# A change to a kernel

A Trainium2 kernel in raw Bass. Each change is traced through the code before it is run; then its result is given, and at the end why.

## The inputs

The reference program's inputs, by name, type and shape:

~~~text
x: float32 [4, 512, 512]
ctx_512: float32 [4, 512, 128]
L0_xattn_q_norm_w: float32 [512]
L0_xattn_k_norm_w: float32 [128]
L0_xattn_w_out: float32 [512, 512]
L0_ffn_W_router: float32 [512, 8]
L0_ffn_W_gate: float32 [512, 1376]
L0_ffn_W_up: float32 [512, 1376]
L0_ffn_W_down: float32 [1376, 512]
L0_ffn_sA_gate: float32 [512, 8]
L0_ffn_sB_gate: float32 [8, 1376]
L0_ffn_sA_up: float32 [512, 8]
L0_ffn_sB_up: float32 [8, 1376]
L0_ffn_sA_down: float32 [1376, 8]
L0_ffn_sB_down: float32 [8, 512]
L0_ffn_A_gate: float32 [8, 512, 8]
L0_ffn_B_gate: float32 [8, 8, 1376]
L0_ffn_A_up: float32 [8, 512, 8]
L0_ffn_B_up: float32 [8, 8, 1376]
L0_ffn_A_down: float32 [8, 1376, 8]
L0_ffn_B_down: float32 [8, 8, 512]
L0_ffn_expert_bias: float32 [8]
L1_xattn_W_k: float32 [128, 128]
L1_xattn_b_k: float32 [128]
L1_xattn_ln_gamma: float32 [512]
L1_xattn_ln_beta: float32 [512]
L1_ffn_router_w: float32 [64, 512]
L1_ffn_w_gate: float32 [64, 512, 192]
L1_ffn_w_up: float32 [64, 512, 192]
L1_ffn_w_down: float32 [64, 192, 512]
~~~

## The kernel

This version passes the check below. Parts that the changes do not touch are left out, as marked.

~~~python
import concourse.bass as bass
from concourse import mybir
F32 = mybir.dt.float32
F32R = mybir.dt.float32r
BF16 = mybir.dt.bfloat16
U32 = mybir.dt.uint32
ALU = mybir.AluOpType
ACT = mybir.ActivationFunctionType
AX = mybir.AxisListType.X
P = 128
B, T, C = 4, 512, 512
NT = T // P
KC = C // P
H, G = 16, 4
HPG = H // G
HD = C // H
CKV = G * HD
ROT = HD // 2
E0, R0 = 8, 8
LR = R0 * (E0 + 1)
# ... lines 21 to 28 stand in the diff
NTOK = B * T
ROWS = NTOK + P
HROW = C + E1
EPS_LN, EPS_RMS, EPS_SIM = 1e-5, 1e-5, 1e-6
class Chain:
    def __init__(self, engine, sem, per, base=0):
        self.engine, self.sem, self.per, self.base, self.n = engine, sem, per, base, 0
    def __call__(self, instruction):
        self.n += 1
        instruction.then_inc(self.sem, 1)
        self.engine.wait_ge(self.sem, self.base + self.n)
    def end(self):
        assert self.n == self.per, (self.sem, self.n, self.per)
def build(nc, x, ctx_in, w, out, hx):
    place = {"at": 16896}
    def sb(name, shape, dt=F32):
        size = 1
        for s in shape[1:]:
            size *= s
        size = -(-size * mybir.dt.size(dt) // 32) * 32
        t = nc.alloc_sbuf_tensor_at(name, shape, dt, offset=place["at"])
        place["at"] += size
        assert place["at"] <= 229344, (name, place["at"])
        return t
    def sem(name):
        return nc.alloc_semaphore(name)
    PS = nc.alloc_psum_tensor("PS", [P, 8 * 512], F32)
    def bank(i, a=0, b=512, parts=P):
        return PS[0:parts, i * 512 + a:i * 512 + b]
    ident = sb("ident", [P, P])
    identb = sb("identb", [P, P], BF16)
    mask_qk = sb("mask_qk", [P, P], BF16)
    mask_kq = sb("mask_kq", [P, P], BF16)
    zrow = sb("zrow", [1, 512], BF16)
# ... lines 63 to 69 stand in the diff
    blockmask = sb("blockmask", [P, NT, P])
    sel = sb("sel", [P, HPG, P], F32R)
    cosw = sb("cosw", [P, NT, C])
    sinw = sb("sinw", [P, NT, C])
# ... lines 74 to 127 left out
    WRAW = [sb(f"WRAW{s}", [P, WCOLS]) for s in range(2)]
    WHI = [sb(f"WHI{s}", [P, WCOLS], F32R) for s in range(2)]
    WLO = [sb(f"WLO{s}", [P, WCOLS], F32R) for s in range(2)]
    SIL = sb("SIL", [P, T])
    HID = sb("HID", [P, T])
# ... lines 133 to 136 left out
    LXH = sb("LXH", [LR, 2, T], F32R)
# ... lines 138 to 172 left out
    names = ("x_loaded ctx_loaded end_sp end_pool end_act end_dve end_pe alone_dve alone_pool alone_pe alone_sp "
             "qab_ready q_ready k_pre norm_in norm_out ctxT_ps ctxT_sb kv_ps kv_act kv_dve "
             "stack_ready stack_T stack_sb_a stack_sb_d v_ready s_ps s_max nm_ready mt_ps rm_ready "
# ... lines 176 to 186 stand in the diff
    scattered = sem("scattered")
    setup_loaded, setup_dve, setup_act, dummy_rows = (sem(n) for n in (
        "setup_loaded", "setup_dve", "setup_act", "dummy_rows"))
    n_loads = [0]
    with nc.Block() as block:
        @block.sync
        def _(sp):
            loads = [(ident, w["ident"]), (identb, w["identb"]), (mask_qk, w["mask_qk"]),
                     (mask_kq, w["mask_kq"]), (iota8, w["iota8"]), (dummy, w["dummy"]),
                     (revt, w["revt"]), (blockmask, w["blockmask"]), (sel_raw, w["sel"]),
                     (cq, w["cos_q"]), (sq, w["sin_q"]), (ck, w["cos_k"]), (sk, w["sin_k"]),
                     (wo_raw, w["wo"]), (ac_raw, w["acat"]), (bd_raw, w["bdown"]),
                     (wk, w["wk"]), (rw, w["rw"])]
            for dst, src in loads:
                n = len(src.shape)
                sp.dma_start(dst[(slice(None),) * n], src).then_inc(setup_loaded, 16)
            sp.dma_start(bk_col[:, :], w["bk"].rearrange("(p a) -> p a", a=1)).then_inc(setup_loaded, 16)
            for dst, src, n in ((bk_row, w["bk"], CKV), (gam, w["gamma"], T), (bet, w["beta"], T),
                                (ebias, w["ebias"], E0), (wq_bc, w["wq"], C), (wkn_bc, w["wkn"], CKV)):
                sp.dma_start(dst[:, :], bcast(src, n)).then_inc(setup_loaded, 16)
            n_loads[0] = len(loads) + 7
            sp.wait_ge(setup_dve, 3)
            sp.dma_start(hx[NTOK:ROWS, :], ZR[:, :]).then_inc(dummy_rows, 16)
            sp.dma_start(out[NTOK:ROWS, :], ZR[:, 0:C]).then_inc(dummy_rows, 16)
            sp.wait_ge(dummy_rows, 32)
        @block.vector
        def _(dve):
            step = Chain(dve, setup_dve, None)
# ... lines 215 to 220 stand in the diff
                                                     (cosk, sink, wkn_bc, ck, sk, G)):
                    def heads(ap, a, b):
                        return ap.rearrange("p (h d) -> p h d", h=nh)[:, :, a:b]
                    def table(ap, a, b):
                        return ap[:, t, a:b].unsqueeze(1).broadcast_to([P, nh, b - a])
                    step(dve.tensor_tensor(heads(tab_c[:, t, :], 0, HD), heads(wt[:, :], 0, HD),
                                           table(c_, 0, HD), ALU.mult))
                    step(dve.tensor_tensor(heads(tab_s[:, t, :], 0, ROT), heads(wt[:, :], ROT, HD),
                                           table(s_, 0, ROT), ALU.mult))
                    step(dve.tensor_tensor(heads(tab_s[:, t, :], ROT, HD), heads(wt[:, :], 0, ROT),
                                           table(s_, ROT, HD), ALU.mult))
            dve.wait_ge(setup_act, 4)
            step(dve.tensor_tensor(woL[:, :, :], wo_raw[:, :, :], woH[:, :, :], ALU.subtract))
            step(dve.tensor_tensor(acL[:, :, :], ac_raw[:, :, :], acH[:, :, :], ALU.subtract))
            step(dve.tensor_tensor(bdL[:, :], bd_raw[:, :], bdH[:, :], ALU.subtract))
        @block.gpsimd
        def _(pool):
            for name in S:
                if name not in BY_DMA:
                    pool.sem_inc(S[name], 1)
            for name in M:
                pool.sem_inc(M[name], 1)
        @block.scalar
        def _(act):
            act.wait_ge(setup_loaded, 16 * n_loads[0])
            for dst, src in ((woH, wo_raw), (acH, ac_raw), (sel, sel_raw)):
                act.activation(dst[:, :, :], src[:, :, :], ACT.Copy).then_inc(setup_act, 1)
            act.activation(bdH[:, :], bd_raw[:, :], ACT.Copy).then_inc(setup_act, 1)
    DVE_B, POOL_B, ACT_B, DVE_G, POOL_G = KSTEPS["dve"], KSTEPS["pool"], KSTEPS["act"], KSTEPS["g_dve"], KSTEPS["g_pool"]
    def batch_start(engine, b):
        for name in ("end_sp", "end_pool", "end_act", "end_dve", "end_pe"):
# ... lines 252 to 257 stand in the diff
            with sp.Fori(0, B) as b:
                batch_start(sp, b)
                alone(sp, "sp")
                sp.dma_start(CTX[:, :, :], rows(ctx_in[bass.ds(b * T, T), :], NT)).then_inc(S["ctx_loaded"], 16)
# ... lines 262 to 269 stand in the diff
                sp.dma_start(WRAW[1][:, :], w["ffn"][P:2 * P, :]).then_inc(w_loaded[1], 16)
                with sp.Fori(1, NF // 2) as i:
                    load_w(2 * i, 0)
                    load_w(2 * i + 1, 1)
                load_w(NF - 1, 0)
                sp.wait_ge(S["key_ready"], 1 + b + 1)
                alone(sp, "sp")
                sp.dma_start(rows(hx[bass.ds(b * T, T), :], NT), HN[:, :, :]).then_inc(S["hx_stored"], 16)
                sp.dma_start(rows(out[bass.ds(b * T, T), :], NT), X[:, :, :]).then_inc(S["out_stored"], 16)
                sp.wait_ge(S["hx_stored"], 16 * (b + 1))
                sp.wait_ge(S["out_stored"], 16 * (b + 1))
                sp.sem_inc(S["end_sp"], 1)
        @block.gpsimd
        def _(pool):
            step = Chain(pool, S["pool_step"], POOL_B)
            with pool.Fori(0, B) as b:
# ... lines 286 to 292 left out
                for t in range(NT):
                    pool.wait_ge(S["qab_ready"], 1 + NT * b + t + 1)
                    pool.tensor_tensor(QR[:, t, :], QA[:, t, :], QB[:, t, :], ALU.add).then_inc(S["q_ready"], 1)
# ... lines 296 to 299 left out
                with pool.Fori(0, G) as g:
# ... lines 301 to 308 left out
                    pool.tensor_tensor(ks[:, :, :, 1, :], kin, ks[:, :, :, 0, :], ALU.subtract).then_inc(S["stack_ready"], 1)
                    for n in range(HPG):
# ... lines 311 to 314 left out
                        pool.tensor_tensor(qs[:, :, 1, :, :], qin, qs[:, :, 0, :, :], ALU.subtract).then_inc(S["stack_ready"], 1)
# ... lines 316 to 319 left out
                    pool.tensor_copy(V5[:, :, 0:HD], CTX[:, :, bass.ds(g * HD, HD)]).then_inc(S["v_ready"], 1)
# ... lines 321 to 323 left out
                def hidden(f, slot):
                    pool.wait_ge(S["hid_ready"], 1 + b * NF + f + 1)
                    pool.wait_ge(S["dn_ps"], 1 + b * NF + f - 1)
                    hid_split(slot)
                def hid_split(slot):
                    alone(pool, "pool")
                    pool.tensor_copy(HH[slot][:, :], HID[:, :]).then_inc(S["hh_ready"], 1)
                def hidden_tail(f, slot):
                    pool.wait_ge(S["hh_ready"], 1 + b * NF + f + 1)
                    pool.tensor_tensor(HL[slot][:, :], HID[:, :], HH[slot][:, :], ALU.subtract).then_inc(S["hl_ready"], 1)
                pool.wait_ge(S["hid_ready"], 1 + b * NF + 1)
                pool.wait_ge(S["dn_ps"], 1 + b * NF)
# ... lines 336 to 348 left out
        def _(act):
            with act.Fori(0, B) as b:
                batch_start(act, b)
                act.wait_ge(S["ctxT_ps"], 1 + b + 1)
                act.activation(XN[:, 0, :], bank(0), ACT.Copy).then_inc(S["ctxT_sb"], 1)
                act.wait_ge(S["kv_ps"], 1 + b + 1)
                act.activation(KVT[:, :], bank(1), ACT.Identity, bias=bk_col[:, 0:1]).then_inc(S["kv_act"], 1)
                with act.Fori(0, G) as g:
                    gi = b * G + g
                    for i, (item, dst) in enumerate(((0, KST), (1, QST[0]), (3, QST[2]))):
                        act.wait_ge(S["stack_T"], 1 + 5 * gi + item + 1)
                        act.activation(dst[:, :], bank(item), ACT.Copy).then_inc(S["stack_sb_a"], 1)
                    for j in range(NT):
                        act.wait_ge(S["st_ps"], 1 + NT * gi + j + 1)
                        n = (NT - j) * P
                        if j == 0:
                            src = PS[:, 4 * 512:8 * 512].rearrange("p (n q) -> p n q", n=HPG)
                        elif j == 1:
                            src = PS[:, 0:4 * 512].rearrange("p (n q) -> p n q", n=HPG)[:, :, 0:n]
                        elif j == 2:
                            src = PS[:, 4 * 512:6 * 512].rearrange("p (n q) -> p n q", n=HPG)
                        else:
                            src = bank(6).rearrange("p (n q) -> p n q", n=HPG)
                        act.activation(PTj(j), src, ACT.Exp).then_inc(S["pt_ready"], 1)
                for t in range(NT):
                    act.wait_ge(S["oT_ps"], 1 + NT * b + t + 1)
                    act.activation(OTH[:, :, t * P:(t + 1) * P], bank(t).rearrange("p (k q) -> p k q", k=KC),
                                   ACT.Copy).then_inc(S["oT_hi"], 1)
                act.wait_ge(S["op_ps"], 1 + NT * (b + 1))
                for t in range(NT):
                    act.wait_ge(S["xT_ps"], 1 + NT * b + t + 1)
                    act.activation(XTH[:, :, t * P:(t + 1) * P], bank(t).rearrange("p (k q) -> p k q", k=KC),
# ... lines 381 to 409 stand in the diff
                    act.wait_ge(S["xT3_ps"], 1 + NT * b + t + 1)
                    act.activation(XTF[:, :, t * P:(t + 1) * P], bank(t).rearrange("p (k q) -> p k q", k=KC),
                                   ACT.Copy).then_inc(S["xT3_sb"], 1)
                act.wait_ge(S["o1_ps"], 1 + b + 1)
                act.activation(OT1[:, :], bank(4), ACT.Copy, scale=float(C) ** -0.5).then_inc(S["o1_sb"], 1)
# ... lines 415 to 418 left out
                for t in range(NT):
                    act.wait_ge(S["xT4_ps"], 1 + NT * b + t + 1)
                    act.activation(XTF[:, :, t * P:(t + 1) * P], bank(4 + t).rearrange("p (k q) -> p k q", k=KC),
                                   ACT.Copy).then_inc(S["xT4_sb"], 1)
# ... lines 423 to 427 left out
        def _(dve):
            step = Chain(dve, S["dve_step"], DVE_B)
            gstep = Chain(dve, S["g_dve"], DVE_G)
            with dve.Fori(0, B) as b:
                step.base, step.n = b * DVE_B, 0
                batch_start(dve, b)
                def sig(instruction, name, value):
                    instruction.then_inc(S[name], 1)
                    dve.wait_ge(S[name], 1 + value)
# ... lines 437 to 452 left out
                dve.wait_ge(S["ctx_loaded"], 16 * (b + 1))
# ... lines 454 to 459 left out
                dve.wait_ge(S["x_loaded"], 16 * (b + 1))
# ... lines 461 to 491 left out
                with dve.Fori(0, G) as g:
# ... lines 493 to 497 left out
                    for i, (t, lo) in enumerate(((3, 0), (2, 4), (1, 0), (0, 2))):
                        dve.wait_ge(S["s_ps"], 1 + NT * gi + i + 1)
                        n = (t + 1) * P
                        if t >= 2:
                            src = PS[:, lo * 512:(lo + 4) * 512].rearrange("p (n k) -> p n k", n=HPG)[:, :, 0:n]
                        else:
                            src = PS[:, lo * 512:lo * 512 + HPG * n].rearrange("p (n k) -> p n k", n=HPG)
# ... lines 505 to 576 left out
                for t in range(NT):
                    ins = dve.tensor_tensor(LG[:, t, :, :], PA[:, t, E0:PJ].rearrange("p (h r) -> p h r", h=2),
                                            WX[:, t, :].unsqueeze(1).broadcast_to([P, 2, LR]), ALU.mult)
                    if t < NT - 1:
# ... lines 581 to 610 stand in the diff
                dve.wait_ge(S["ld_hi"], 1 + b + 1)
                sig(dve.tensor_tensor(LDL[:, :], bank(3, parts=LR), LDH[:, :], ALU.subtract), "ld_lo", b + 1)
                for t in range(NT):
                    dve.wait_ge(S["ffn_ps"], 1 + NT * b + t + 1)
                    sig(dve.tensor_tensor(X[:, t, :], bank(4 + t), X[:, t, :], ALU.add), "x2_ready", NT * b + t + 1)
# ... lines 616 to 652 left out
                sig(dve.tensor_scalar(MK[:, :, :], SR[:, :, :], 0.0, None, ALU.is_lt), "mk_ready", b + 1)
                step(dve.tensor_tensor(SR[:, :, :], MK[:, :, :], SC[:, :, :], ALU.mult))
                step(dve.tensor_reduce(sm[2][:, :], SR[:, :, :], AX, ALU.add))
                step(dve.tensor_scalar(sm[3][:, :], sm[2][:, :], 1e-20, None, ALU.add))
                step(dve.reciprocal(sm[2][:, :], sm[3][:, :]))
# ... lines 658 to 664 stand in the diff
        @block.tensor
        def _(pe):
            def three(dst, a, b_, first, last, **kw):
                pe.matmul(dst, a[0], b_[0], start=first, stop=False, **kw)
                pe.matmul(dst, a[0], b_[1], start=False, stop=False, **kw)
                return pe.matmul(dst, a[1], b_[0], start=False, stop=last, **kw)
            with pe.Fori(0, B) as b:
                batch_start(pe, b)
                pe.wait_ge(S["ctx_loaded"], 16 * (b + 1))
# ... lines 674 to 686 left out
                with pe.Fori(0, G) as g:
# ... lines 688 to 723 left out
                    pe.transpose(bank(3, 0, P), NM2[:, :], ident[:, :]).then_inc(S["mt_ps"], 1)
# ... lines 725 to 764 left out
                for t in range(NT):
# ... lines 766 to 768 left out
                        mm = three(bank(4 + t // 2, (t % 2) * 256, (t % 2) * 256 + PJ),
                                   (XTH[:, k, sl], XTL[:, k, sl]), (acH[:, k, :], acL[:, k, :]), k == 0, k == KC - 1)
                    if t % 2:
# ... lines 772 to 778 stand in the diff
                            c0 = k * 2 * P + h * P
                            three(bank(bk), (hi[:, c0:c0 + P], lo[:, c0:c0 + P]), (XTH[:, k, :], XTL[:, k, :]),
                                  k == 0, False)
                        c0 = WBG + h * P
                        three(bank(bk), (hi[0:LR, c0:c0 + P], lo[0:LR, c0:c0 + P]), (LXH[:, h, :], LXL[:, h, :]),
# ... lines 784 to 789 stand in the diff
                        three(bank(2, t * LR, (t + 1) * LR), (HH[slot][:, sl], HL[slot][:, sl]),
                              (hi[:, WAD:WAD + LR], lo[:, WAD:WAD + LR]), False, False, skip_group_check=True)
                        mm = three(bank(4 + t), (HH[slot][:, sl], HL[slot][:, sl]),
                                   (hi[:, WD:WD + C], lo[:, WD:WD + C]), False, False, skip_group_check=True)
                    mm.then_inc(S["dn_ps"], 1)
                pe.wait_ge(S["lg_ready"], 1 + b + 1)
                for h in range(2):
                    for t in range(NT):
                        mm = pe.transpose(bank(6 + h, t * P, (t + 1) * P, parts=LR), LG[:, t, h, :], ident[:, :])
                    mm.then_inc(S["lx_ps"], 1)
# ... lines 800 to 804 left out
                alone(pe, "pe")
                with pe.Fori(0, NF // 2) as i:
                    for d in (1, 2):
                        gate_up(2 * i + d, d % 2)
# ... lines 809 to 814 stand in the diff
                    mm = three(bank(2, t * LR, (t + 1) * LR), (HH[slot][:, sl], HL[slot][:, sl]),
                               (hi[:, WAD:WAD + LR], lo[:, WAD:WAD + LR]), False, True, skip_group_check=True)
                mm.then_inc(S["ha_ps"], 1)
# ... lines 818 to 821 left out
                mm.then_inc(S["dn_ps"], 1)
# ... lines 823 to 856 left out
                alone(pe, "pe")
                for t in range(NT):
                    mm = pe.transpose(bank(1, t * P, (t + 1) * P, parts=E1), MK[:, t, :], ident[:, :])
                mm.then_inc(S["mk_ps"], 1)
# ... lines 861 to 913 stand in the diff
            def load(e, s):
                sp.dma_start(W1[s][:, :, :], w["w1"][bass.ds(e * P, P), :].rearrange(
                    "p (k f) -> p k f", k=KC)).then_inc(w1_loaded[s], 16)
                sp.dma_start(W2[s][:, :, :], w["w2"][bass.ds(e * FH, FH), :].rearrange(
                    "p (h c) -> p h c", h=2)).then_inc(w2_loaded[s], 16)
            for s in range(NW):
                load(s, s)
            with sp.Fori(1, E1 // NW) as i:
                for s in range(NW):
                    sp.wait_ge(M["y_ps"], 1 + i * NW + s + 1 - NW)
                    alone(sp, "sp")
                    sp.wait_ge(w1_loaded[s], 16 * i)
                    sp.wait_ge(w2_loaded[s], 16 * i)
                    alone(sp, "sp")
# ... lines 928 to 938 stand in the diff
                                        ).then_inc(gathered[s], 16)
            def scatter(e, s, first=False):
                if not first:
                    pool.wait_ge(scattered, 16 * e)
                    alone(pool, "pool")
                pool.sem_inc(M["added"], 1)
# ... lines 945 to 1038 stand in the diff
    c = {}
    c["ident"] = np.eye(P, dtype=np.float32)
    bf = mybir.dt.np(BF16)
    c["identb"] = np.eye(P).astype(bf)
# ... lines 1043 to 1047 left out
    c["revt"] = np.tile(2 * NTOK - np.arange(NTOK, dtype=np.float32), (E1, 1))
# ... lines 1049 to 1112 left out
~~~

## The check

Each version is built for the chip and then run in the instruction-level simulator with its race detector on. The run must end, and the outputs must be finite and agree with the reference within bounds. A version can fail by a data race, a semaphore race, a deadlock, NaN or inf, wrong values, a read of memory that it has not written, or a refusal by the build. The simulator fills memory that was never written with NaN and refuses most reads of bytes that still belong to an earlier tile.

## Change 1, to the kernel above

~~~diff
--- before.py
+++ after.py
@@ -21,8 +21,9 @@
 DFF = 1376
 NF = -(-DFF // P)
 PJ = E0 + 2 * LR
-WG, WU, WD = 0, P, KC * 2 * P
-WBG, WBU, WAD = WD + C, WD + C + P, WD + C + 2 * P
+WBG = KC * 2 * P
+WBU, WD = WBG + P, WBG + 2 * P
+WAD = WD + C
 WCOLS = WAD + LR
 E1, K1, F1, CAP = 64, 8, 192, 128
 FH = F1 // 2
@@ -63,7 +64,9 @@
     iota8 = sb("iota8", [P, E0])
     dummy = sb("dummy", [P, 1])
     revt = sb("revt", [E1, NTOK])
-    KEY = sb("KEY", [E1, NTOK])
+    KEYS = [sb(f"KEYS{i}", [E1, CAP + T]) for i in range(2)]
+    LST = sb("LST", [E1, CAP])
+    next8 = sb("next8", [E1, 8])
     mhalf = sb("mhalf", [P, 8])
     IDX = sb("IDX", [P, E1], U32)
     part3_base = place["at"]
@@ -176,11 +179,11 @@
              "st_ps pt_ready pv_ps o_ready "
              "oT_ps oT_hi oT_lo op_ps x1_ready "
              "xn_ready xT_ps xT_hi xT_lo pj_ps pa_ready sig_ready lg_ready lx_ps lx_hi lx_lo "
-             "w_hi w_lo gate_ps up_ps sil_ready hid_ready hh_ready hl_ready dn_ps ha_ps "
+             "wg_hi wg_lo wd_hi wd_lo gate_ps up_ps sil_ready hid_ready hh_ready hl_ready dn_ps ha_ps "
              "ld_ready ld_ps ld_hi ld_lo ffn_ps x2_ready "
              "xn3_ready xT3_ps xT3_sb o1_ps o1_sb sim_ps y_ready e_ready x3_ready "
              "xn4_ready xT4_ps xT4_sb lgt_ps lgt_max lgt_exp mk_ready mk_ps key_ready "
-             "hx_stored out_stored dve_step pool_step g_dve g_pool").split()
+             "hx_stored out_stored dve_step pool_step g_dve g_pool list_dve").split()
     S = {n: sem(n) for n in names}
     w_loaded = [sem("w_loaded0"), sem("w_loaded1")]
     M = {n: sem("m_" + n) for n in ("idx xgt_ps xgt_sb gu_ps sil wc hm hmt_ps hmt_sb y_ps y_sb added".split())}
@@ -215,6 +218,8 @@
             step(dve.memset(ZR[:, :], 0.0))
             step(dve.memset(zrow[:, :], 0.0))
             step(dve.memset(mhalf[:, :], -0.5))
+            step(dve.memset(LST[:, :], 0.0))
+            step(dve.memset(KEYS[0][:, CAP:CAP + T], 0.0))
             dve.wait_ge(setup_loaded, 16 * n_loads[0])
             for t in range(NT):
                 for tab_c, tab_s, wt, c_, s_, nh in ((cosw, sinw, wq_bc, cq, sq, H),
@@ -252,6 +257,16 @@
             engine.wait_ge(S[name], 1 + b)
     def alone(engine, name):
         engine.sem_inc(S["alone_" + name], 1)
+    def list_round(dve, n, c):
+        step = Chain(dve, S["list_dve"], 6, n * 6)
+        for h in range(2):
+            src, dst = KEYS[h], KEYS[1 - h]
+            alone(dve, "dve")
+            step(dve.max(next8[:, :], src[:, :]))
+            alone(dve, "dve")
+            step(dve.match_replace(dst[:, :], next8[:, :], src[:, :], -1.0))
+            step(dve.tensor_copy(LST[:, bass.ds(16 * c + 8 * h, 8)], next8[:, :]))
+        step.end()
     with nc.Block() as block:
         @block.sync
         def _(sp):
@@ -262,8 +277,10 @@
                 sp.dma_start(XIN[:, :, :], rows(x[bass.ds(b * T, T), :], NT)).then_inc(S["x_loaded"], 16)
                 sp.wait_ge(S["x1_ready"], 1 + NT * (b + 1))
                 def load_w(f, slot):
-                    sp.wait_ge(S["w_hi"], 1 + b * NF + f - 1)
-                    sp.wait_ge(S["w_lo"], 1 + b * NF + f - 1)
+                    sp.wait_ge(S["wg_hi"], 1 + b * NF + f - 1)
+                    sp.wait_ge(S["wg_lo"], 1 + b * NF + f - 1)
+                    sp.wait_ge(S["wd_hi"], 1 + b * NF + f - 1)
+                    sp.wait_ge(S["wd_lo"], 1 + b * NF + f - 1)
                     alone(sp, "sp")
                     sp.dma_start(WRAW[slot][:, :], w["ffn"][bass.ds(f * P, P), :]).then_inc(w_loaded[slot], 16)
                 sp.dma_start(WRAW[0][:, :], w["ffn"][0:P, :]).then_inc(w_loaded[0], 16)
@@ -381,29 +398,34 @@
                                    ACT.Copy).then_inc(S["xT_hi"], 1)
                 act.wait_ge(S["pa_ready"], 1 + b + 1)
                 act.activation(r8[0][:, :, :], PA[:, :, 0:E0], ACT.Exp, scale=-1.0).then_inc(S["sig_ready"], 1)
-                def whi(f, slot, loads):
+                N0, N1 = NF // 2 + 1, NF // 2
+                def wg_hi(f, slot, loads):
                     act.wait_ge(w_loaded[slot], 16 * loads)
-                    act.activation(WHI[slot][:, :], WRAW[slot][:, :], ACT.Copy).then_inc(S["w_hi"], 1)
-                N0, N1 = NF // 2 + 1, NF // 2
-                whi(0, 0, b * N0 + 1)
-                for h in range(2):
-                    act.wait_ge(S["lx_ps"], 1 + 2 * b + h + 1)
-                    act.activation(LXH[:, h, :], bank(6 + h, parts=LR), ACT.Copy).then_inc(S["lx_hi"], 1)
-                whi(1, 1, b * N1 + 1)
+                    act.activation(WHI[slot][:, 0:WD], WRAW[slot][:, 0:WD], ACT.Copy).then_inc(S["wg_hi"], 1)
+                def wd_hi(slot):
+                    act.activation(WHI[slot][:, WD:WCOLS], WRAW[slot][:, WD:WCOLS], ACT.Copy).then_inc(S["wd_hi"], 1)
                 def silu(f):
                     act.wait_ge(S["gate_ps"], 1 + b * NF + f + 1)
                     act.wait_ge(S["hid_ready"], 1 + b * NF + f)
                     act.activation(SIL[:, :], bank(0), ACT.Silu).then_inc(S["sil_ready"], 1)
-                silu(0)
+                def chunk(f, slot, next_loads):
+                    if next_loads is not None:
+                        act.wait_ge(S["up_ps"], 1 + b * NF + f)
+                        wg_hi(f + 1, 1 - slot, next_loads)
+                    if not (isinstance(f, int) and f < 2):
+                        act.wait_ge(S["dn_ps"], 1 + b * NF + f - 1)
+                    wd_hi(slot)
+                    silu(f)
+                wg_hi(0, 0, b * N0 + 1)
+                for h in range(2):
+                    act.wait_ge(S["lx_ps"], 1 + 2 * b + h + 1)
+                    act.activation(LXH[:, h, :], bank(6 + h, parts=LR), ACT.Copy).then_inc(S["lx_hi"], 1)
+                chunk(0, 0, b * N1 + 1)
                 with act.Fori(0, NF // 2 - 1) as i:
                     for d in (1, 2):
-                        act.wait_ge(S["dn_ps"], 1 + b * NF + 2 * i + d)
-                        whi(None, (d + 1) % 2, (b * N0 + i + 2) if d == 1 else (b * N1 + i + 2))
-                        silu(2 * i + d)
-                act.wait_ge(S["dn_ps"], 1 + b * NF + NF - 2)
-                whi(None, 0, (b + 1) * N0)
-                silu(NF - 2)
-                silu(NF - 1)
+                        chunk(2 * i + d, d % 2, (b * N0 + i + 2) if d == 1 else (b * N1 + i + 2))
+                chunk(NF - 2, 1, (b + 1) * N0)
+                chunk(NF - 1, 0, None)
                 act.wait_ge(S["ld_ps"], 1 + b + 1)
                 act.activation(LDH[:, :], bank(3, parts=LR), ACT.Copy).then_inc(S["ld_hi"], 1)
                 for t in range(NT):
@@ -581,30 +603,32 @@
                         step(ins)
                     else:
                         sig(ins, "lg_ready", b + 1)
-                def wlo(n, slot):
-                    dve.wait_ge(S["w_hi"], 1 + b * NF + n + 1)
-                    sig(dve.tensor_tensor(WLO[slot][:, :], WRAW[slot][:, :], WHI[slot][:, :], ALU.subtract),
-                        "w_lo", b * NF + n + 1)
-                def hid(n):
-                    dve.wait_ge(S["sil_ready"], 1 + b * NF + n + 1)
-                    dve.wait_ge(S["up_ps"], 1 + b * NF + n + 1)
-                    dve.wait_ge(S["hl_ready"], 1 + b * NF + n)
-                    sig(dve.tensor_tensor(HID[:, :], SIL[:, :], bank(1), ALU.mult), "hid_ready", b * NF + n + 1)
-                wlo(0, 0)
+                def w_rest(n, slot, a, z, hi, lo):
+                    dve.wait_ge(S[hi], 1 + b * NF + n + 1)
+                    sig(dve.tensor_tensor(WLO[slot][:, a:z], WRAW[slot][:, a:z], WHI[slot][:, a:z], ALU.subtract),
+                        lo, b * NF + n + 1)
+                def chunk(f, slot, last=False):
+                    if not last:
+                        w_rest(f + 1, 1 - slot, 0, WD, "wg_hi", "wg_lo")
+                    w_rest(f, slot, WD, WCOLS, "wd_hi", "wd_lo")
+                    dve.wait_ge(S["sil_ready"], 1 + b * NF + f + 1)
+                    dve.wait_ge(S["up_ps"], 1 + b * NF + f + 1)
+                    dve.wait_ge(S["hl_ready"], 1 + b * NF + f)
+                    sig(dve.tensor_tensor(HID[:, :], SIL[:, :], bank(1), ALU.mult), "hid_ready", b * NF + f + 1)
+                w_rest(0, 0, 0, WD, "wg_hi", "wg_lo")
                 for h in range(2):
                     dve.wait_ge(S["lx_hi"], 1 + 2 * b + h + 1)
                     sig(dve.tensor_tensor(LXL[:, h, :], bank(6 + h, parts=LR), LXH[:, h, :], ALU.subtract),
                         "lx_lo", 2 * b + h + 1)
-                wlo(1, 1)
-                hid(0)
+                step(dve.tensor_copy(KEYS[0][:, 0:CAP], LST[:, :]))
+                chunk(0, 0)
                 alone(dve, "dve")
                 with dve.Fori(0, NF // 2 - 1) as i:
                     for d in (1, 2):
-                        wlo(2 * i + d + 1, (d + 1) % 2)
-                        hid(2 * i + d)
-                wlo(NF - 1, 0)
-                hid(NF - 2)
-                hid(NF - 1)
+                        chunk(2 * i + d, d % 2)
+                        list_round(dve, (NF // 2 - 1) * 2 * b + 2 * i + d - 1, 2 * i + d - 1)
+                chunk(NF - 2, 1)
+                chunk(NF - 1, 0, last=True)
                 dve.wait_ge(S["ha_ps"], 1 + b + 1)
                 sig(dve.tensor_tensor(LG[:, :, 0, :], bank(2, 0, NT * LR).rearrange("p (t r) -> p t r", t=NT),
                                       WX[:, :, :], ALU.mult), "ld_ready", b + 1)
@@ -658,7 +682,7 @@
                 step(dve.tensor_tensor(HN[:, :, C:HROW], SR[:, :, :],
                                        sm[2][:, :].unsqueeze(2).broadcast_to([P, NT, E1]), ALU.mult))
                 dve.wait_ge(S["mk_ps"], 1 + b + 1)
-                sig(dve.tensor_tensor(KEY[:, bass.ds(b * T, T)], bank(1, parts=E1), revt[:, bass.ds(b * T, T)],
+                sig(dve.tensor_tensor(KEYS[0][:, CAP:CAP + T], bank(1, parts=E1), revt[:, bass.ds(b * T, T)],
                                       ALU.mult), "key_ready", b + 1)
                 dve.sem_inc(S["end_dve"], 1)
             step.end()
@@ -772,7 +796,7 @@
                         mm.then_inc(S["pj_ps"], 1)
                 def gate_up(f, slot):
                     hi, lo = WHI[slot], WLO[slot]
-                    pe.wait_ge(S["w_lo"], 1 + b * NF + f + 1)
+                    pe.wait_ge(S["wg_lo"], 1 + b * NF + f + 1)
                     for h, (bk, free, done) in enumerate(((0, "sil_ready", "gate_ps"), (1, "hid_ready", "up_ps"))):
                         pe.wait_ge(S[free], 1 + b * NF + f)
                         for k in range(KC):
@@ -784,6 +808,7 @@
                               False, True).then_inc(S[done], 1)
                 def down(f, slot):
                     hi, lo = WHI[slot], WLO[slot]
+                    pe.wait_ge(S["wd_lo"], 1 + b * NF + f + 1)
                     pe.wait_ge(S["hl_ready"], 1 + b * NF + f + 1)
                     for t in range(NT):
                         sl = slice(t * P, (t + 1) * P)
@@ -809,6 +834,7 @@
                         down(2 * i + d - 1, (d + 1) % 2)
                 slot = (NF - 1) % 2
                 hi, lo = WHI[slot], WLO[slot]
+                pe.wait_ge(S["wd_lo"], 1 + b * NF + NF)
                 pe.wait_ge(S["hl_ready"], 1 + b * NF + NF)
                 for t in range(NT):
                     sl = slice(t * P, (t + 1) * P)
@@ -861,53 +887,33 @@
                 pe.wait_ge(S["key_ready"], 1 + b + 1)
                 pe.sem_inc(S["end_pe"], 1)
     place["at"] = part3_base
-    LST = sb("LST", [E1, CAP])
-    KEY2 = sb("KEY2", [E1, NTOK])
-    next8 = [sb(f"next8_{h}", [E1, 8]) for h in range(2)]
     LT = sb("LT", [P, E1])
     lv = sb("lv", [P, E1])
-    list_step, list_ready, list_ps = sem("list_step"), sem("list_ready"), sem("list_ps")
-    W1 = [sb(f"W1_{s}", [P, KC, 2 * F1]) for s in range(4)]
-    W2 = [sb(f"W2_{s}", [FH, 2, C]) for s in range(4)]
-    with nc.Block() as block:
-        @block.vector
-        def _(dve):
-            with dve.Fori(0, CAP // 16) as i:
-                step = Chain(dve, list_step, 6, i * 6)
-                for h, (src, dst) in enumerate(((KEY, KEY2), (KEY2, KEY))):
-                    step(dve.max(next8[h][:, :], src[:, :]))
-                    alone(dve, "dve")
-                    step(dve.match_replace(dst[:, :], next8[h][:, :], src[:, :], -1.0))
-                    step(dve.tensor_copy(LST[:, bass.ds(i * 16 + 8 * h, 8)], next8[h][:, :]))
-                    alone(dve, "dve")
-                step.end()
-            done = CAP // 16 * 6
-            dve.memset(lv[:, :], 0.0).then_inc(list_ready, 1)
-            dve.wait_ge(list_ps, 1)
-            dve.wait_ge(list_ready, 1)
-            step = Chain(dve, list_step, 5, done)
-            lt = bank(0, 0, E1)
-            step(dve.tensor_scalar(lv[:, :], lt, 0.0, None, ALU.is_gt))
-            step(dve.tensor_scalar(LT[:, :], lt, -1.0, float(2 * NTOK), ALU.mult, ALU.add))
-            step(dve.tensor_scalar(LT[:, :], LT[:, :], dummy[:, 0:1], None, ALU.subtract))
-            step(dve.tensor_tensor(LT[:, :], LT[:, :], lv[:, :], ALU.mult))
-            step(dve.tensor_scalar(IDX[:, :], LT[:, :], dummy[:, 0:1], None, ALU.add))
-        @block.tensor
-        def _(pe):
-            pe.wait_ge(list_ready, 1)
-            pe.transpose(bank(0, 0, E1), LST[:, :], ident[0:E1, 0:E1]).then_inc(list_ps, 1)
-    IDX1 = [sb(f"IDX1_{s}", [P, 1], U32) for s in range(4)]
-    XG = [sb(f"XG{s}", [P, HROW]) for s in range(4)]
+    NW, NX = 8, 8
+    W1 = [sb(f"W1_{s}", [P, KC, 2 * F1]) for s in range(NW)]
+    W2 = [sb(f"W2_{s}", [FH, 2, C]) for s in range(NW)]
+    IDX1 = [sb(f"IDX1_{s}", [P, 1], U32) for s in range(NX)]
+    XG = [sb(f"XG{s}", [P, HROW]) for s in range(NX)]
     XGT = [sb(f"XGT{s}", [P, KC, P]) for s in range(2)]
     WC = [sb(f"WC{s}", [P, 1]) for s in range(2)]
     SL = [sb(f"SL{s}", [P, F1]) for s in range(2)]
     HM = [sb(f"HM{s}", [P, F1]) for s in range(2)]
     HMT = [sb(f"HMT{s}", [FH, 2, P]) for s in range(2)]
-    YE = [sb(f"YE{s}", [P, C]) for s in range(2)]
-    w1_loaded = [sem(f"w1_loaded{s}") for s in range(4)]
-    w2_loaded = [sem(f"w2_loaded{s}") for s in range(4)]
-    gathered = [sem(f"gathered{s}") for s in range(4)]
-    NW = 4
+    YE = [sb(f"YE{s}", [P, C]) for s in range(4)]
+    lst_ready, lst_ps, idx_ready = sem("lst_ready"), sem("lst_ps"), sem("idx_ready")
+    w1_loaded = [sem(f"w1_loaded{s}") for s in range(NW)]
+    w2_loaded = [sem(f"w2_loaded{s}") for s in range(NW)]
+    gathered = [sem(f"gathered{s}") for s in range(NX)]
+    AHEAD = 4
+    def experts(engine, body, start, stop):
+        rounds = (stop - start) // NW
+        def call(i, d):
+            body((i * NW + start + d), (start + d) % NW, i + (start + d) // NW)
+        with engine.Fori(0, rounds) as i:
+            for d in range(NW):
+                call(i, d)
+        for e in range(start + rounds * NW, stop):
+            body(e, e % NW, e // NW)
     with nc.Block() as block:
         @block.sync
         def _(sp):
@@ -928,11 +934,10 @@
                     load(i * NW + s, s)
         @block.gpsimd
         def _(pool):
-            def gather(e, s, ahead):
+            def gather(e, s):
                 alone(pool, "pool")
                 pool.tensor_copy(IDX1[s][:, :], IDX[:, bass.ds(e, 1)]).then_inc(M["idx"], 1)
-            def start_gather(n, s):
-                pool.wait_ge(M["idx"], 1 + n)
+                pool.wait_ge(M["idx"], 1 + e + 1)
                 alone(pool, "pool")
                 pool.indirect_dma_start(out=XG[s][:, :], out_offset=None, in_=hx,
                                         in_offset=bass.IndirectOffsetOnAxis(ap=IDX1[s][:, 0:1], axis=0),
@@ -945,94 +950,140 @@
                 pool.wait_ge(M["y_sb"], 1 + e + 1)
                 alone(pool, "pool")
                 pool.indirect_dma_start(out=out, out_offset=bass.IndirectOffsetOnAxis(ap=IDX1[s][:, 0:1], axis=0),
-                                        in_=YE[s % 2][:, :], in_offset=None, compute_op=ALU.add,
+                                        in_=YE[s % 4][:, :], in_offset=None, compute_op=ALU.add,
                                         ).then_inc(scattered, 16)
-            def expert(e, s, first=False, last=False):
-                if not last:
-                    ahead = (s + 2) % NW
-                    pool.wait_ge(M["hm"], 1 + e)
-                    if not first:
-                        pool.wait_ge(scattered, 16 * e)
-                    gather(e + 2, ahead, None)
-                    start_gather(e + 3, ahead)
-                scatter(e, s, first)
-            for s in range(2):
-                gather(s, s, 0)
-                start_gather(s + 1, s)
-            for s in range(NW):
-                expert(s, s, first=(s == 0))
+            def expert(e, s, r):
+                scatter(e, s)
+                pool.wait_ge(M["hm"], 1 + e + AHEAD - NX + 1)
+                gather(e + AHEAD, (s + AHEAD) % NX)
+            pool.wait_ge(idx_ready, 1)
+            for e in range(AHEAD):
+                gather(e, e)
+            for e in range(AHEAD):
+                scatter(e, e, first=(e == 0))
+                gather(e + AHEAD, e + AHEAD)
             alone(pool, "pool")
-            with pool.Fori(1, E1 // NW - 1) as i:
-                for s in range(NW):
-                    expert(i * NW + s, s)
-            for s in range(NW):
-                expert(E1 - NW + s, s, last=(s >= 2))
+            experts(pool, expert, AHEAD, E1 - AHEAD)
+            for e in range(E1 - AHEAD, E1):
+                scatter(e, e % NX)
             pool.wait_ge(scattered, 16 * E1)
         @block.tensor
         def _(pe):
-            with pe.Fori(0, E1 // NW) as i:
-                for s in range(NW):
-                    e = i * NW + s
-                    u = s % 2
-                    pe.wait_ge(gathered[s], 16 * (i + 1))
-                    pe.wait_ge(M["xgt_sb"], 1 + e)
-                    for k in range(KC):
-                        mm = pe.transpose(bank(u, k * P, (k + 1) * P), XG[s][:, k * P:(k + 1) * P], ident[:, :])
-                    mm.then_inc(M["xgt_ps"], 1)
-                    pe.wait_ge(w1_loaded[s], 16 * (i + 1))
-                    pe.wait_ge(M["xgt_sb"], 1 + e + 1)
-                    pe.wait_ge(M["hm"], 1 + e)
-                    for k in range(KC):
-                        mm = pe.matmul(bank(2 + u, 0, 2 * F1), XGT[u][:, k, :], W1[s][:, k, :], start=(k == 0),
-                                       stop=(k == KC - 1))
-                    mm.then_inc(M["gu_ps"], 1)
-                    pe.wait_ge(M["hm"], 1 + e + 1)
-                    for h in range(2):
-                        mm = pe.transpose(bank(4 + u, h * P, (h + 1) * P, parts=FH), HM[u][:, h * FH:(h + 1) * FH],
-                                          ident[:, :])
-                    mm.then_inc(M["hmt_ps"], 1)
-                    pe.wait_ge(w2_loaded[s], 16 * (i + 1))
-                    pe.wait_ge(M["hmt_sb"], 1 + e + 1)
-                    pe.wait_ge(M["y_sb"], 1 + e)
-                    for h in range(2):
-                        mm = pe.matmul(bank(6 + u), HMT[u][:, h, :], W2[s][:, h, :], start=(h == 0), stop=(h == 1))
-                    mm.then_inc(M["y_ps"], 1)
+            def rows_T(e, s, r):
+                pe.wait_ge(gathered[s], 16 * (r + 1))
+                pe.wait_ge(M["xgt_sb"], 1 + e - 1 if not isinstance(e, int) or e > 1 else 1)
+                for k in range(KC):
+                    mm = pe.transpose(bank(s % 2, k * P, (k + 1) * P), XG[s][:, k * P:(k + 1) * P], ident[:, :])
+                mm.then_inc(M["xgt_ps"], 1)
+            def gate_up(e, s, r):
+                pe.wait_ge(w1_loaded[s], 16 * (r + 1))
+                pe.wait_ge(M["xgt_sb"], 1 + e + 1)
+                pe.wait_ge(M["hm"], 1 + e - 1 if not isinstance(e, int) or e > 1 else 1)
+                for k in range(KC):
+                    mm = pe.matmul(bank(2 + s % 2, 0, 2 * F1), XGT[s % 2][:, k, :], W1[s][:, k, :], start=(k == 0),
+                                   stop=(k == KC - 1))
+                mm.then_inc(M["gu_ps"], 1)
+            def hidden_T(e, s):
+                pe.wait_ge(M["hm"], 1 + e + 1)
+                pe.wait_ge(M["hmt_sb"], 1 + e)
+                for h in range(2):
+                    mm = pe.transpose(bank(4 + s % 2, h * P, (h + 1) * P, parts=FH), HM[s % 2][:, h * FH:(h + 1) * FH],
+                                      ident[:, :])
+                mm.then_inc(M["hmt_ps"], 1)
+            def down(e, s, r):
+                pe.wait_ge(w2_loaded[s], 16 * (r + 1))
+                pe.wait_ge(M["hmt_sb"], 1 + e + 1)
+                pe.wait_ge(M["y_sb"], 1 + e)
+                for h in range(2):
+                    mm = pe.matmul(bank(6 + s % 2), HMT[s % 2][:, h, :], W2[s][:, h, :], start=(h == 0), stop=(h == 1))
+                mm.then_inc(M["y_ps"], 1)
+            pe.wait_ge(lst_ready, 2)
+            pe.transpose(bank(0, 0, E1), LST[:, :], ident[0:E1, 0:E1]).then_inc(lst_ps, 1)
+            pe.wait_ge(idx_ready, 1)
+            rows_T(0, 0, 0)
+            gate_up(0, 0, 0)
+            rows_T(1, 1, 0)
+            def expert(e, s, r):
+                last = isinstance(e, int) and e == E1 - 1
+                gate_up(e, s, r)
+                hidden_T(e - 1, (s - 1) % NW)
+                if not last:
+                    rows_T(e + 1, (s + 1) % NW, r + (s + 1) // NW)
+                down(e - 1, (s - 1) % NW, r if s else r - 1)
+            experts(pe, expert, 1, E1)
+            hidden_T(E1 - 1, NW - 1)
+            down(E1 - 1, NW - 1, E1 // NW - 1)
         @block.scalar
         def _(act):
-            with act.Fori(0, E1 // NW) as i:
-                for s in range(NW):
-                    e = i * NW + s
-                    u = s % 2
-                    act.wait_ge(M["xgt_ps"], 1 + e + 1)
-                    act.wait_ge(M["gu_ps"], 1 + e)
-                    act.activation(XGT[u][:, :, :], bank(u).rearrange("p (k q) -> p k q", k=KC),
-                                   ACT.Copy).then_inc(M["xgt_sb"], 1)
-                    act.wait_ge(M["gu_ps"], 1 + e + 1)
-                    act.wait_ge(M["hm"], 1 + e)
-                    act.activation(SL[u][:, :], bank(2 + u, 0, F1), ACT.Silu).then_inc(M["sil"], 1)
-                    act.wait_ge(M["y_ps"], 1 + e + 1)
-                    act.wait_ge(M["added"], 1 + e)
-                    act.activation(YE[u][:, :], bank(6 + u), ACT.Copy).then_inc(M["y_sb"], 1)
+            def rows_T(e, u):
+                act.wait_ge(M["xgt_ps"], 1 + e + 1)
+                act.wait_ge(M["gu_ps"], 1 + e - 1 if not isinstance(e, int) or e > 1 else 1)
+                act.activation(XGT[u][:, :, :], bank(u).rearrange("p (k q) -> p k q", k=KC),
+                               ACT.Copy).then_inc(M["xgt_sb"], 1)
+            def silu(e, u):
+                act.wait_ge(M["gu_ps"], 1 + e + 1)
+                act.wait_ge(M["hm"], 1 + e - 1 if not isinstance(e, int) or e > 1 else 1)
+                act.activation(SL[u][:, :], bank(2 + u, 0, F1), ACT.Silu).then_inc(M["sil"], 1)
+            def down(e, s):
+                act.wait_ge(M["y_ps"], 1 + e + 1)
+                if not isinstance(e, int) or e > 3:
+                    act.wait_ge(M["added"], 1 + e - 3)
+                act.activation(YE[s % 4][:, :], bank(6 + s % 2), ACT.Copy).then_inc(M["y_sb"], 1)
+            rows_T(0, 0)
+            silu(0, 0)
+            rows_T(1, 1)
+            def expert(e, s, r):
+                silu(e, s % 2)
+                if not (isinstance(e, int) and e == E1 - 1):
+                    rows_T(e + 1, (s + 1) % 2)
+                down(e - 1, (s - 1) % NW)
+            for e in range(1, 5):
+                expert(e, e, 0)
+            experts(act, expert, 5, E1)
+            down(E1 - 1, NW - 1)
         @block.vector
         def _(dve):
-            with dve.Fori(0, E1 // NW) as i:
-                for s in range(NW):
-                    e = i * NW + s
-                    u = s % 2
-                    dve.wait_ge(gathered[s], 16 * (i + 1))
-                    dve.wait_ge(M["hmt_ps"], 1 + e)
-                    dve.tensor_copy(WC[u][:, :], XG[s][:, bass.ds(C + e, 1)]).then_inc(M["wc"], 1)
-                    dve.wait_ge(M["wc"], 1 + e + 1)
-                    dve.wait_ge(M["sil"], 1 + e + 1)
-                    dve.scalar_tensor_tensor(out=HM[u][:, :], in0=SL[u][:, :], scalar=WC[u][:, 0:1],
-                                             in1=bank(2 + u, F1, 2 * F1), op0=ALU.mult,
-                                             op1=ALU.mult).then_inc(M["hm"], 1)
-                    dve.wait_ge(M["hmt_ps"], 1 + e + 1)
-                    dve.wait_ge(M["y_ps"], 1 + e)
-                    dve.tensor_copy(HMT[u][:, :, :], bank(4 + u, 0, 2 * P, parts=FH).rearrange(
-                        "p (h q) -> p h q", h=2)).then_inc(M["hmt_sb"], 1)
-BY_DMA = {"x_loaded", "ctx_loaded", "hx_stored", "out_stored", "dve_step", "g_dve", "g_pool"}
-KSTEPS = {"dve": 152, "pool": 0, "act": 0, "g_dve": 5, "g_pool": 6}
+            dve.tensor_copy(KEYS[0][:, 0:CAP], LST[:, :]).then_inc(lst_ready, 1)
+            dve.wait_ge(lst_ready, 1)
+            done = B * (NF // 2 - 1) * 2
+            alone(dve, "dve")
+            with dve.Fori(0, CAP // 16) as i:
+                list_round(dve, done + i, i)
+            dve.wait_ge(S["list_dve"], 6 * (done + CAP // 16))
+            dve.memset(lv[:, :], 0.0).then_inc(lst_ready, 1)
+            dve.wait_ge(lst_ps, 1)
+            dve.wait_ge(lst_ready, 2)
+            step = Chain(dve, S["list_dve"], 4, 6 * (done + CAP // 16))
+            lt = bank(0, 0, E1)
+            step(dve.tensor_scalar(lv[:, :], lt, 0.0, None, ALU.is_gt))
+            step(dve.tensor_scalar(LT[:, :], lt, -1.0, float(2 * NTOK), ALU.mult, ALU.add))
+            step(dve.tensor_scalar(LT[:, :], LT[:, :], dummy[:, 0:1], None, ALU.subtract))
+            step(dve.tensor_tensor(LT[:, :], LT[:, :], lv[:, :], ALU.mult))
+            dve.tensor_scalar(IDX[:, :], LT[:, :], dummy[:, 0:1], None, ALU.add).then_inc(idx_ready, 1)
+            def gated(e, s, r):
+                u = s % 2
+                dve.wait_ge(M["hm"], 1 + e - 1 if not isinstance(e, int) or e > 1 else 1)
+                dve.tensor_copy(WC[u][:, :], XG[s][:, bass.ds(C + e, 1)]).then_inc(M["wc"], 1)
+                dve.wait_ge(M["wc"], 1 + e + 1)
+                dve.wait_ge(M["sil"], 1 + e + 1)
+                dve.scalar_tensor_tensor(out=HM[u][:, :], in0=SL[u][:, :], scalar=WC[u][:, 0:1],
+                                         in1=bank(2 + u, F1, 2 * F1), op0=ALU.mult,
+                                         op1=ALU.mult).then_inc(M["hm"], 1)
+            def hidden_T(e, u):
+                dve.wait_ge(M["hmt_ps"], 1 + e + 1)
+                dve.wait_ge(M["y_ps"], 1 + e - 1 if not isinstance(e, int) or e > 1 else 1)
+                dve.tensor_copy(HMT[u][:, :, :], bank(4 + u, 0, 2 * P, parts=FH).rearrange(
+                    "p (h q) -> p h q", h=2)).then_inc(M["hmt_sb"], 1)
+            dve.wait_ge(gathered[0], 16)
+            gated(0, 0, 0)
+            def expert(e, s, r):
+                hidden_T(e - 1, (s - 1) % 2)
+                dve.wait_ge(gathered[s], 16 * (r + 1))
+                gated(e, s, r)
+            experts(dve, expert, 1, E1)
+            hidden_T(E1 - 1, 1)
+BY_DMA = {"x_loaded", "ctx_loaded", "hx_stored", "out_stored", "dve_step", "g_dve", "g_pool", "list_dve"}
+KSTEPS = {"dve": 153, "pool": 0, "act": 0, "g_dve": 5, "g_pool": 6}
 def shape_constants():
     import numpy as np
     p = np.arange(P)
~~~

### Trace

1. Hunks in order.
 - Constants: weight columns become WBG=1024, WBU=1152, WD=1280, WAD=1792, WCOLS=1864.
 - SBUF: KEY gives way to KEYS[0..1] [64,640], LST and next8.
 - Semaphores: w_hi/w_lo become wg_*/wd_*; list_dve is new.
 - Setup: two memsets are added. `list_round` is new.
 - SP `load_w` has four waits. Act and DVE FFN chunks split the gate and down columns. The KEYS target changes. PE waits on wg_lo and wd_lo.
 - The list block merges into the expert block: NW=NX=8, YE has 4 slots, gathers run 4 ahead, PE is software-pipelined.
 - KSTEPS dve is 153.

2. Space. KEY was 8192 B; the new set is 2·2560+512+32 = 5664 B. In part 3, W1 is 8·6144, W2 8·4096, XG 8·2304, YE 4·2048, with about 8 KiB more: near 117 KB from a base near 33 KB. That is far below 229344. The left-out host packing of `w["ffn"]` cannot be checked against the new columns.

3. List algorithm. NF=11, so a batch runs 4·2=8 rounds of 16 = 128 = CAP. Batch b merges the keys of b-1 (zeros for b=0), and the last block runs `CAP // 16` = 8 rounds for batch 3. Earlier tokens have larger keys, and merging the top 128 equals the global top 128. KEYS[1] is fully written by `match_replace` before `max` reads it. LST and `KEYS[0][:, CAP:CAP + T]` are memset in setup, and the LST copy writes the rest of KEYS[0] before the rounds. No fresh bytes are read.

4. List counters. `Chain(dve, S["list_dve"], 6, n * 6)` with n = 8b+2i+d-1 gives 0..7, 8..15, up to 31; the last block continues at 32..39. list_dve is in BY_DMA, so it has no initial 1, and the chain's base is exact. `step.end()` sees 6. The main chain gains one `step` (the LST copy), 152 to 153.

5. Could the gate half of WHI/WLO be overwritten too soon? Chunk f writes slot 1-slot for f+1 after `up_ps >= 1+b*NF+f`, so gate_up(f-1), the last reader, is done; it had itself waited for wg_lo. The down half waits `dn_ps >= 1+b*NF+f-1`, so down(f-2) is done. For f=0 the batch barrier covers. For f=9, the next is slot 0 with (b+1)·6 loads, which is chunk 10. Act's count for chunk 2 is b·6+2, also right.

6. WRAW: load(f) needs wg_hi, wg_lo, wd_hi, wd_lo ≥ 1+bNF+f-1, so chunks 0..f-2 are consumed. Any cycle? Act's wg_hi(f+1) needs load(f+1), which needs wd_lo(f-1), finished in DVE's chunk(f-1). wd_hi(f) needs down(f-2), which PE runs before gate_up(f). No cycle closes. The inlined last down waits `wd_lo >= 1+bNF+NF`.

7. Start of the last block. DVE copies LST, runs the rounds, waits list_dve, then memsets lv, taking lst_ready to 2. PE waits 2, transposes LST into bank 0; DVE reads it after lst_ps; PE touches bank 0 again only after `idx_ready`. Pool also waits idx_ready before IDX.

8. PE and Act slots. rows_T(e) waits xgt_sb ≥ 1+e-1: copy e-2 left bank e%2. gate_up(e) waits hm ≥ e: gated(e-2) left bank 2+u. hidden_T(e) waits hmt_sb 1+e, and down(e) waits y_sb 1+e. Act's XGT waits gu_ps for e-2, SL waits hm for e-2. DVE's HM[u] follows hidden_T(e-1), so PE has read e-2. HMT waits y_ps ≥ 1+e-1, so down(e-2) is done.

9. Liveness: PE runs gate_up(1), hidden_T(0), rows_T(2), down(0). gate_up(1) needs Act's rows_T(1), issued after silu(0); hidden_T(0) needs gated(0). The four initial gathers cover rows_T(2), and scatter(0) waits down(0). For PE, `experts(1, 64)` gives 7 rounds (1..56) and a tail 57..63; d=7 gives s=0, r=i+1, and down(e-1) uses r-1. No wait precedes its producer in a ring.

10. XG and IDX1 reuse. Pool's `hm >= 1 + e - 3` before gather(e+4) proves gated(e-4) done, hence also PE's transposes of that slot. IDX1 of e-4 was read by scatter e-4, and scatter(e) waited scattered ≥ 16e. W1/W2 reloads wait for y_ps of e-8.

11. YE reuse. Does Act's `added >= 1 + e - 3` free slot e%4? M["added"] starts at 1. `pool.sem_inc(M["added"], 1)` in scatter(n) comes after `scattered >= 16n` but before scatter n is issued. A value of e-2 therefore means scatters 0..e-4 have incremented, which proves only 0..e-5 landed. The previous reader of the slot is scatter e-4. The old two-slot wait, `1 + e`, proved e-2 and was exact; this one is short by one.

12. Does another chain cover it? For e=4: PE runs down(4) in expert(5), after rows_T(6). gather(6) is issued after scatter(2), which waited scattered ≥ 32, so scatter 0 has landed. In general down(e) follows rows_T(e+2), whose gather follows `scattered >= 16(e-2)`, proving 0..e-3. The middle closes.

13. The tail: expert(63) has `last`, so rows_T(64) is absent. down(62) needs scatter 58; gather(63) follows scatter(59), which waited 16·59, proving 0..58: closed. down(63) writes YE[3], last read by scatter 59. Act waits added ≥ 61, supplied by scatter(59)'s own increment. Neither y_ps, y_sb nor hm brings in `scattered >= 16*60`.

14. What remains is that gather(63) was issued after scatter(59) on the Pool queue and its completion precedes down(63). The Trainium skill's DMA page tells authors that the completion semaphore is the ordering they have, and that nothing orders DMAs across engines; it does say that within one queue of one engine a later completion implies an earlier descriptor has finished reading. So the overwrite is probably harmless in time, but no semaphore wait separates the scatter's read from Act's write. A detector that follows semaphores sees an unordered pair.

15. Weighing. Lists, FFN slots, banks and liveness close. One fault remains: `act.wait_ge(M["added"], 1 + e - 3)` is one short, and at e=63 nothing else supplies scatter 59's completion before Act rewrites YE[3]. Values would likely stay right, so the forecast is a data race report; a detector that credits queue order for reads would let the version pass.

Verdict before the run: it fails with a data race (chance of passing: 43 in 100).

### Result

The version passed the check.

## Why change 1 passed

A near version failed with a data race:

~~~text
RaceCondition: Single-core race (core 0)
WRITE(LST_59) without proper synchronization with prior op READ(LST_59) which is PE instruction #5537, but this WRITE is only synchronized with PE instructions through #5536.
Prior Instruction I-3489 :  PE Matmult wait:S[lst_ready]>=1 out=[dt.float32@PS_set:[[4096, 128], [1, 64]]] in=[dt.float32@ident_49_set:[[128, 64], [1, 64]], dt.float32@LST_59_set:[[128, 64], [1, 128]]] start_tensor_calc=True stop_tensor_calc=True is_transpose=True tile_size=(64, 128) tile_position=(0, 0)  update:S[lst_ps]++1
[cut]
~~~

From that version to this one:

~~~diff
--- before.py
+++ after.py
@@ -998,5 +998,5 @@
                     mm = pe.matmul(bank(6 + s % 2), HMT[s % 2][:, h, :], W2[s][:, h, :], start=(h == 0), stop=(h == 1))
                 mm.then_inc(M["y_ps"], 1)
-            pe.wait_ge(lst_ready, 1)
+            pe.wait_ge(lst_ready, 2)
             pe.transpose(bank(0, 0, E1), LST[:, :], ident[0:E1, 0:E1]).then_inc(lst_ps, 1)
             pe.wait_ge(idx_ready, 1)
~~~

The pass holds where the last block joins list building to the transpose. DVE increments `lst_ready` first on `dve.tensor_copy(KEYS[0][:, 0:CAP], LST[:, :])`. Then come eight `list_round` calls, whose `tensor_copy(LST[:, bass.ds(16 * c + 8 * h, 8)], ...)` rewrites LST. Only after `dve.wait_ge(S["list_dve"], 6 * (done + CAP // 16))`, that is 6·40 = 240, does the memset of `lv` raise the count to 2. PE's `pe.wait_ge(lst_ready, 2)` therefore starts the transpose after the last write.

The near version waited for 1, so PE could read LST once the copy finished. The message shows that Matmult with `wait:S[lst_ready]>=1` reading `LST_59`, and a later WRITE that nothing orders after it. The writer is not named; likely it is the `list_round` copy. The rule is the message's: a write must be synchronized with the prior read.

The other tight place is YE[3] at e=63. `added` proves only scatters 0 to 58. Gather 63, however, is issued after scatter 59 on the Pool queue, and PE's `gathered` wait precedes down(63). The Trainium skill's DMA page says each engine's semaphore write lands only after that engine's earlier writes, and that all 16 engines post it on SWDGE. How the checker closed this pair is not printed; likely through that queue order.

The trace in hindsight. Steps 14 and 15 went wrong. Step 14 says "no semaphore wait separates the scatter's read from Act's write" and assumes a detector that ignores queue order. Yet PE's `pe.wait_ge(gathered[s], 16 * (r + 1))` does wait on a DMA issued behind scatter 59. The warning that step 14 cites concerns issuing a dependent DMA without waiting for the earlier one; here the later DMA's full completion is waited for. Step 14 quoted the read half of the page's rule but left out the strongly ordered semaphore write, which covers scatter 59. The printed code and the page showed this ordering before the run, though not that the checker would credit it.

Steps 11 to 13 count correctly: `added` alone is one short, and only e=63 needs the queue argument. The passing version keeps that thin wait, and the pass does not settle it for the chip.

Step 7 names the line that matters, but passes over why 2 and not 1: the first increment comes before the rounds that rewrite LST. Step 2 undercounts slightly: the smaller part-3 tensors take 10048 B, not about 8 KiB, so the total is near 119 KB, which still fits.

To carry over. When one semaphore marks both the start and the end of a rewrite on another engine, list its increments in order and check that the reader's count is reached only after the last write. Before calling a buffer reuse unordered, check whether a full completion wait on a later DMA of the same Pool queue covers the earlier one.
